# A change to a kernel

A Trainium2 kernel in raw Bass for eight cores. Each change is traced through the code before it is run; then its result is given, and at the end why.

## The inputs

From the reference program:

~~~python
kernel_name = 'mk_conv_preact_d2_conv_nchw8_758457'
_drawn_inputs = setup_inputs
def setup_inputs(seed: int = 0):
    np.random.seed(seed)
    _w = jnp.asarray
    def _rec_inputs():
        import jax
        import jax.numpy as jnp
        _gk = jax.random.key(seed)
        x = 1.508e-05 + 1 * jax.random.normal(jax.random.fold_in(_gk, 1), (8, 8, 1024, 1024), jnp.float32)
        return x
    x = _rec_inputs()
    def _L0_conv_setup():
        import jax, jax.numpy as jnp
        from jax import lax
        import numpy as np
        K = 13
        SIGMA = 6.0
        C = 8
        PAD = K // 2
        def _scipy_gaussian_kernel_2d(kernel_size: int, sigma: float) -> np.ndarray:
            radius = int(4.0 * sigma + 0.5)
            x = np.arange(-radius, radius + 1, dtype=np.float64)
            g1d = np.exp(-0.5 / (sigma * sigma) * x * x)
            g1d /= g1d.sum()
            delta = np.zeros(kernel_size, dtype=np.float64)
            delta[kernel_size // 2] = 1.0
            padded = np.pad(delta, radius, mode='symmetric')
            k1d = np.convolve(padded, g1d, mode='valid')
            k2d = np.outer(k1d, k1d)
            return k2d.astype(np.float32)
        key = jax.random.key(seed)
        x = jax.random.normal(key, (8, C, 1024, 1024), dtype=jnp.float32)
        k2d = _scipy_gaussian_kernel_2d(K, SIGMA)
        w = jnp.tile(jnp.asarray(k2d)[None, None], (C, 1, 1, 1))
        return {'x': x, 'w': w}
    _L0_conv_all = _L0_conv_setup()
    _L0_conv_in = {k: v for k, v in _L0_conv_all.items() if k in ('w', )}
    del _L0_conv_all
    def _L1_conv_setup():
        import jax, jax.numpy as jnp
        import numpy as np
        from jax import lax
        TEMPERATURE = 1.0
        def binarize(w, temperature=TEMPERATURE):
            replace = jnp.clip(w, -1.0, 1.0)
            mean = jnp.mean(jnp.abs(w), axis=(-1, -2, -3), keepdims=True)
            binary = jnp.sign(jnp.clip(w / max(temperature, 0.0), -1.0, 1.0))
            return (lax.stop_gradient(binary - replace) + replace) * mean
        key = jax.random.key(seed)
        k1, k2, k3 = jax.random.split(key, 3)
        x = jax.random.normal(k1, (16, 8, 1024, 1024), dtype=jnp.float32)
        weight = jax.random.normal(k2, (8, 8, 3, 3), dtype=jnp.float32)
        bias = jax.random.normal(k3, (8,), dtype=jnp.float32)
        return {'x': x, 'weight': weight, 'bias': bias}
    _L1_conv_all = _L1_conv_setup()
    _L1_conv_in = {k: v for k, v in _L1_conv_all.items() if k in ('weight', 'bias', )}
    del _L1_conv_all
    return {
        "x": x,
        "L0_conv_w": _L0_conv_in["w"],
        "L1_conv_weight": _L1_conv_in["weight"],
        "L1_conv_bias": _L1_conv_in["bias"],
    }
def setup_inputs(seed=0):
    import zlib
    import numpy as np
    out = dict(_drawn_inputs(seed))
    spreads = {}
    factors = {'L0_conv_w': 24.349}
    for name, (base, spread) in spreads.items():
        noise = np.random.default_rng([zlib.crc32(name.encode()), seed]).standard_normal(out[name].shape)
        drawn = base * np.exp(spread * noise) if base else spread * noise
        out[name] = jnp.asarray(drawn.astype(out[name].dtype))
    for name, factor in factors.items():
        out[name] = (out[name] * factor).astype(out[name].dtype)
    return out
~~~

## The kernel

This version passes the check below. Parts that the changes do not touch are left out, as marked.

~~~python
CORES, C, H, W = 8, 8, 1024, 1024
NCH = C
GROUP_CH = 2
NG = NCH // GROUP_CH
P = 128
K0, PAD0 = 13, 6
RB, CB = 16, 8
A_OUT, J_OUT = H // RB, W // CB
J_IN = J_OUT + 2
CH = CB // 2
P_HALF = RB * CH
SUB = 2
PAIRS = A_OUT // SUB
A_IN = A_OUT + 1
PARTS = 3
MID, DOWN, UP = range(PARTS)
BLK_W = 3 * P
NB = 2 * BLK_W
TAP_SPLIT = (RB - PAD0) * CB
NW = PARTS * BLK_W
XCOLS = A_IN * J_IN
EDGE = (H * W - (A_IN - 2) * RB * (J_IN - 3) * CB) // P
P_T = 8
A_T = SUB * P_T
TILES = PAIRS // P_T
CHUNKS = NCH * TILES
GROUP_CHUNKS = GROUP_CH * TILES
STEPS = PARTS * TILES
PIECES = 2 * TILES
PIECE_ROWS = [A_T // 2 * n for n in range(PIECES)] + [A_IN]
PX = P_T * J_IN
PY = P_T * J_OUT
ROW_ORDER = (1, 0)
NBN = 16
UNIT_STEPS = (0, 5, 1) * 5 + (2,)
WEIGHT_STEP = (8, 5)
RING = 6
LEAD = 4
Y_TILES = 3
SIGNS_CHUNK = CHUNKS - GROUP_CHUNKS
GSCALE = 16.0
WSCALE = 1024.0
EPS = 1e-5
WIN, STEP = 16, 14
NWIN = (H - WIN) // STEP + 1
UNITS = -(-NWIN // 2)
UN = 8
Y1_GAP = 17
FIRST_PIECES = ((slice(0, 1), slice(0, CB // 2)), (slice(0, 1), slice(CB // 2, CB)), (slice(1, 2), slice(0, CB)))
def build(nc, xb, edge, band, w0, centre, bias0, band1, band1_edge, w1, bias1, gmask, y1, y2):
    from contextlib import ExitStack
    from concourse import mybir
    F32, F16 = mybir.dt.float32, mybir.dt.float16
    ALU, ACT, AX = mybir.AluOpType, mybir.ActivationFunctionType, mybir.AxisListType
    def after(engine, signal, count):
        if count > 0:
            engine.wait_ge(signal, count)
    with ExitStack() as ctx:
        def sb(name, shape, dt=F32):
            return ctx.enter_context(nc.sbuf_tensor(name, shape, dt))
        def sem(name):
            return ctx.enter_context(nc.semaphore(name))
        acc = ctx.enter_context(nc.psum_tensor("acc", [P, 8, 512], F32))
        xs = [sb(f"x{s}", [P, XCOLS]) for s in range(3)]
        xv = [x[:].rearrange("p (a j) -> p a j", a=A_IN) for x in xs]
        mixed = sb("mixed", [P, 2 * PX])
        halves = sb("halves", [P, RING * 2 * PX], F16)
        hi = [halves[:, (2 * r) * PX:(2 * r + 1) * PX] for r in range(RING)]
        lo = [halves[:, (2 * r + 1) * PX:(2 * r + 2) * PX] for r in range(RING)]
        sides = sb("sides", [P, RING * PX], F16)
        PS = 4 * J_IN
        side_hi = [sides[:, 2 * r * PS:(2 * r + 1) * PS] for r in range(RING)]
        side_lo = [sides[:, (2 * r + 1) * PS:(2 * r + 2) * PS] for r in range(RING)]
        half = [sb(f"half{s}", [P, PY]) for s in range(2)]
        square_buf = sb("square_buf", [P, 2 * PY], F16)
        yst = sb("yst", [P, Y_TILES * SUB * PY])
        bandf = sb("bandf", [P, NB])
        weights = [sb(f"weights{s}", [P, 2 * NW], F16) for s in range(2)]
        whi = [w[:, 0:NW] for w in weights]
        wlo = [w[:, NW:] for w in weights]
        both = [w[:].rearrange("p (h n) -> p h n", h=2) for w in weights]
        ctr = sb("ctr", [P, 2 * P])
        edge_buf = sb("edge_buf", [P, 2 * GROUP_CH * EDGE])
        edges = [edge_buf[:, s * GROUP_CH * EDGE:(s + 1) * GROUP_CH * EDGE] for s in range(2)]
        w0_first, w0_rest = [t.rearrange("p (c k) -> p c k", k=K0 * K0) for t in (
            half[0][:, 0:GROUP_CH * K0 * K0], yst[:, 0:(NCH - GROUP_CH) * K0 * K0])]
        xbn = sb("xbn", [P, (2 * NBN + 1) * 6])
        mv, wmax, bias_c = sb("mv", [P, 2]), sb("wmax", [P, C]), sb("bias_c", [P, NCH])
        average = sb("average", [P, P])
        act_gate = sb("act_gate", [P, 1])
        vpart, dev, var, root, rroot, twice, rsig, sigma, total = [
            sb(n, [P, 1]) for n in ("vpart", "dev", "var", "root", "rroot", "twice", "rsig", "sigma",
                                    "total")]
        mean, unmean = [sb(n, [P, NG]) for n in ("mean", "unmean")]
        gain = [sb(f"gain{s}", [P, 1]) for s in range(2)]
        wgain = [sb(f"wgain{s}", [P, 1]) for s in range(2)]
        unscale, level, unlevel = [sb(n, [P, NCH]) for n in ("unscale", "level", "unlevel")]
        ysum, ysq = sb("ysum", [P, SUB * CHUNKS]), sb("ysq", [P, SUB * CHUNKS])
        UC = 2 * W
        JP = J_OUT + 2
        yin = [xs[2 * (s // 4)][:, (s % 4) * UC:(s % 4 + 1) * UC] for s in range(UN)]
        u_parts = [xs[1][:, s * 2 * CB * JP:(s + 1) * 2 * CB * JP].bitcast(F16)
                   .rearrange("p (w h c j) -> p w h c j", w=2, h=2, c=CB) for s in range(4)]
        u_nrm = [halves[:, s * 2 * UC:(s + 1) * 2 * UC].bitcast(F32) for s in range(2)]
        yout = [yst[:, s * UC:(s + 1) * UC] for s in range(3)] + [mixed[:, 0:UC]]
        NB1 = 3 * P
        b1f, pos = [xs[2][:, n * NB1:(n + 1) * NB1] for n in range(2)]
        NE1 = 3 * 2 * C
        edge1, edge_pos = [sb(n, [P, NE1]) for n in ("edge1", "edge_pos")]
        sign = sb("sign", [P, NB1], F16)
        w1s = sb("w1s", [P, C * 9])
        wabs, oscale, bias_p = sb("wabs", [P, 1]), sb("oscale", [P, 1]), sb("bias_p", [P, 1])
        mask = sb("mask", [P, NG])
        part_sums = sb("part_sums", [P, 2 * NCH])
        own, own_sums, moments = sb("own", [P, NCH]), sb("own_sums", [P, 2 * NCH]), sb("moments", [P, 2])
        sel = sb("sel", [P, NG])
        mean_x, mean_y, vr, rt, rrt, tw, rs, gain_y, shift_n = [
            sb(n, [P, 1]) for n in ("mean_x", "mean_y", "vr", "rt", "rrt", "tw", "rs", "gain_y", "shift_n")]
        piece_loaded = [[sem(f"piece_loaded{s}_{n}") for n in range(PIECES)] for s in range(3)]
        edge_loaded = [sem(f"edge_loaded{s}") for s in range(2)]
        band_loaded = sem("band_loaded")
        const_loaded, w0_first_loaded, w0_rest_loaded = [
            sem(n) for n in ("const_loaded", "w0_first_loaded", "w0_rest_loaded")]
        signs_loaded = sem("signs_loaded")
        average_ready, act_gate_ready = sem("average_ready"), sem("act_gate_ready")
        wmax_ready, dve_step = sem("wmax_ready"), sem("dve_step")
        part_mean_ready, mean_summed, mean_ready = sem("part_mean_ready"), sem("mean_summed"), sem("mean_ready")
        part_var_ready, var_summed = sem("part_var_ready"), sem("var_summed")
        var_ready, root_ready, gain_ready = sem("var_ready"), sem("root_ready"), sem("gain_ready")
        wgain_ready, centre_added, whi_ready, wlo_ready, weights_ready = (
            sem("wgain_ready"), sem("centre_added"), sem("whi_ready"), sem("wlo_ready"), sem("weights_ready"))
        mixed_ready, centred = sem("mixed_ready"), sem("centred")
        hi_ready, lo_ready = sem("hi_ready"), sem("lo_ready")
        side_ready = [sem(f"side_ready{r}") for r in range(RING)]
        part_done, half_ready, rows_ready, squared = (
            sem("part_done"), sem("half_ready"), sem("rows_ready"), sem("squared"))
        y_stored = [sem(f"y_stored{s}") for s in range(Y_TILES)]
        yin_loaded = [sem(f"yin_loaded{s}") for s in range(UN)]
        signs_ready, sums_ready, sums_done = sem("signs_ready"), sem("sums_ready"), sem("sums_done")
        vr_ready, rt_ready, tables_ready = sem("vr_ready"), sem("rt_ready"), sem("tables_ready")
        u_norm_ready, u_hi_ready, u_lo_ready = sem("u_norm_ready"), sem("u_hi_ready"), sem("u_lo_ready")
        first_hi_ready, first_lo_ready, first_split_ready = (
            sem("first_hi_ready"), sem("first_lo_ready"), sem("first_split_ready"))
        u_split_ready, u_conv_done = sem("u_split_ready"), sem("u_conv_done")
        added = [sem(f"added{s}") for s in range(UN)]
        stored = [sem(f"stored{s}") for s in range(4)]
        def part_rows(t):
            return t.rearrange("p (a j) -> p a j", j=J_IN)
        def part_source(n, part):
            if part == DOWN:
                return part_rows(mixed[:, n % 2 * PX:(n % 2 + 1) * PX])
            return x_rows(n, 1 if part == MID else 0)
        def x_rows(n, d):
            a = A_T * (n % TILES) + d
            return xv[n // TILES % 3][:, a:a + SUB * (P_T - 1) + 1:SUB, :]
        def y_rows(n, i):
            s = n % Y_TILES
            tile = yst[:, s * SUB * PY:(s + 1) * SUB * PY].rearrange("p (a j) -> p a j", j=J_OUT)
            return tile[:, i::SUB, :]
        def half_rows(n):
            return half[n % 2][:].rearrange("p (a j) -> p a j", j=J_OUT)
        def sums(part):
            return acc[:, 2 * part:2 * part + 2, :].rearrange("p b (a j) -> p (b a) j", j=J_OUT)
        mean_of_all, var_of_all = acc[:, 2 * PARTS, 0:1], acc[:, 2 * PARTS + 1, 0:1]
        mean_sums = acc[:, 2 * PARTS, 0:2 * NCH]
        def piece_of(k, n):
            return piece_loaded[k % 3][n], 16 * (k // 3 + 1)
        def tile_stored(n):
            return y_stored[n % Y_TILES], 16 * (n // Y_TILES + 1)
        def windows(u):
            return range(min(2, NWIN - 2 * u))
        def unit_added(u):
            return added[u % UN], u // UN + 1
        def unit_stored(u):
            twice = (u % 4 == 0) + (u == UNITS - 1)
            return stored[u % 4], 16 * (u // 4 + 1 + twice)
        block = ctx.enter_context(nc.Block())
        @block.sync
        def _(sp):
            def load_piece(k, n):
                cols = slice(PIECE_ROWS[n] * J_IN, PIECE_ROWS[n + 1] * J_IN)
                sp.dma_start(xs[k % 3][:, cols], xb[k, :, cols]).then_inc(piece_loaded[k % 3][n], 16)
            def load_w0(dst, k0, k1, loaded):
                sp.dma_start(dst, w0[k0:k1].partition_broadcast(P)).then_inc(loaded, 16)
            def load_band(k):
                after(sp, wlo_ready, k)
                sp.dma_start(bandf[:], band[k]).then_inc(band_loaded, 16)
            def load_edge(g):
                sp.dma_start(edges[g % 2], edge[g]).then_inc(edge_loaded[g % 2], 16)
            def stack_side(m):
                r = m % RING
                sp.wait_ge(hi_ready, m + 1)
                sp.dma_start(side_hi[r][P_HALF:P], hi[r][0:P_HALF, PS:]).then_inc(side_ready[r], 16)
                sp.wait_ge(lo_ready, m + 1)
                sp.dma_start(side_lo[r][P_HALF:P], lo[r][0:P_HALF, PS:]).then_inc(side_ready[r], 16)
            def store_tile(n):
                k, t = divmod(n, TILES)
                s, q = n % Y_TILES, RB * A_T * t
                tile = yst[:, s * SUB * PY:(s + 1) * SUB * PY]
                sp.wait_ge(rows_ready, SUB * (n + 1))
                rows = y1[k:k + 1, q:q + RB * A_T, :].rearrange("k (a r) w -> (k r) a w", r=RB)
                rows = rows.rearrange("r a (c j) -> r c a j", c=CB)
                rows = rows.rearrange("r c a j -> (r c) a j")
                sp.dma_start(rows, tile.rearrange("p (a j) -> p a j", a=A_T)).then_inc(y_stored[s], 16)
            def load_unit(u):
                s = u % UN
                if u >= UN:
                    sp.wait_ge(*unit_added(u - UN))
                for w in windows(u):
                    q = STEP * (2 * u + w)
                    sp.dma_start(yin[s][:, w * W:(w + 1) * W],
                                 y1[:, q:q + WIN, :].rearrange("c q w -> q c w")).then_inc(yin_loaded[s], 16)
            for n in range(PIECES):
                load_piece(0, n)
            load_edge(0)
            for n in range(PIECES):
                load_piece(1, n)
            load_w0(w0_first, 0, GROUP_CH, w0_first_loaded)
            load_band(0)
            sp.dma_start(ctr[:], centre).then_inc(const_loaded, 16)
            sp.dma_start(bias_c[:], bias0).then_inc(const_loaded, 16)
            load_w0(w0_rest, GROUP_CH, NCH, w0_rest_loaded)
            for n in range(PIECES - LEAD):
                load_piece(2, n)
            LEAD_U = UN
            FIRST_UNITS = range(PARTS * CHUNKS - LEAD, PARTS * CHUNKS)
            for m in range(-LEAD, PARTS * CHUNKS):
                ahead, part = divmod(m + LEAD, PARTS)
                k, t = divmod(ahead, TILES)
                if m % PARTS == UP and m >= PARTS:
                    store_tile(m // PARTS - 1)
                if m in FIRST_UNITS:
                    sp.wait_ge(*tile_stored(CHUNKS - TILES))
                    load_unit(FIRST_UNITS.index(m))
                if ahead < CHUNKS:
                    stack_side(m + LEAD)
                    if 0 <= m < LEAD:
                        load_piece(2, PIECES - LEAD + m)
                    if m == PARTS * SIGNS_CHUNK:
                        for dst, src in ((b1f, band1), (edge1[:], band1_edge), (w1s[:], w1), (bias_p[:], bias1),
                                         (mask[:], gmask)):
                            sp.dma_start(dst, src).then_inc(signs_loaded, 16)
                    if m == UP:
                        load_band(1)
                        load_edge(1)
                    if part in (MID, DOWN) and 1 <= ahead <= (NCH - 3) * TILES:
                        load_piece((ahead - 1) // TILES + 3, 2 * ((ahead - 1) % TILES) + part)
                    if t == 1 and part == UP and 1 <= k < NCH - 1:
                        load_band(k + 1)
                    g, first = divmod(ahead, GROUP_CHUNKS)
                    if first == 0 and part == UP and 1 <= g < NG - 1:
                        load_edge(g + 1)
            store_tile(CHUNKS - 1)
            sp.wait_ge(signs_ready, 1)
            for u in range(4, LEAD_U):
                load_unit(u)
            for n in range(CHUNKS - Y_TILES, CHUNKS):
                sp.wait_ge(*tile_stored(n))
            for u in range(LEAD_U, UNITS):
                load_unit(u)
            for s in range(4):
                sp.wait_ge(*unit_stored(UNITS - 4 + (s - UNITS) % 4))
        @block.gpsimd
        def _(pool):
            def mix(n, part):
                if part == DOWN:
                    k, t = divmod(n, TILES)
                    for i in range(2 * t, min(2 * t + 3, PIECES)):
                        pool.wait_ge(*piece_of(k, i))
                    after(pool, lo_ready, PARTS * (n - 2) + DOWN + 1)
                else:
                    pool.wait_ge(mixed_ready, 2 * n + 1)
                    after(pool, lo_ready, PARTS * (n - 2) + UP + 1)
                nc.gpsimd.tensor_tensor(part_source(n, part), x_rows(n, 2 if part == DOWN else 0), x_rows(n, 1),
                                        ALU.subtract).then_inc(mixed_ready, 1)
            nc.gpsimd.memset(average[:], 1.0 / P).then_inc(average_ready, 1)
            for n in range(CHUNKS):
                if n == 1:
                    pool.wait_ge(weights_ready, 1)
                mix(n, DOWN)
                if n % GROUP_CHUNKS == 0:
                    pool.wait_ge(part_mean_ready, n // GROUP_CHUNKS + 1)
                mix(n, UP)
        @block.tensor
        def _(pe):
            def average_means(g):
                pe.wait_ge(part_mean_ready, g + 1)
                nc.tensor.matmul(mean_of_all, average[:], mv[:, 0:1], start=True, stop=True).then_inc(mean_summed, 1)
            def average_vars(g):
                pe.wait_ge(part_var_ready, g + 1)
                nc.tensor.matmul(var_of_all, average[:], vpart[:], start=True, stop=True).then_inc(var_summed, 1)
            def full_blocks(m, starts, stops):
                n, part = divmod(m, PARTS)
                k, r = n // TILES, m % RING
                for wt, srcs in ((whi, (hi, lo)), (wlo, (hi,))):
                    for j in range(2):
                        for src in srcs:
                            for a in (0, 4):
                                w = part * BLK_W + j * P
                                mm = nc.tensor.matmul(sums(part)[:, a:a + 4, :], wt[k % 2][:, w:w + P],
                                                      part_rows(src[r])[:, a:a + 4, j:j + J_OUT],
                                                      start=starts and j == 0 and wt is whi and src is hi,
                                                      stop=stops and wt is wlo and j == 1)
                return mm
            def half_blocks(m, starts, stops):
                n, part = divmod(m, PARTS)
                k, r = n // TILES, m % RING
                w = part * BLK_W + 2 * P
                top, low = slice(0, P_HALF), slice(P_HALF, P)
                pe.wait_ge(side_ready[r], 32 * (m // RING + 1))
                for i, (wt, top_src, low_src) in enumerate(((whi, hi, side_hi), (whi, lo, side_lo),
                                                            (wlo, hi, side_hi))):
                    flags = dict(start=starts and i == 0, stop=stops and i == 2)
                    nc.tensor.matmul(sums(part)[:, 0:4, :], wt[k % 2][top, w:w + P],
                                     part_rows(top_src[r])[top, 0:4, 2:2 + J_OUT], **flags)
                    mm = nc.tensor.matmul(sums(part)[:, 4:8, :], wt[k % 2][low, w:w + P],
                                          part_rows(low_src[r])[low, :, 2:2 + J_OUT], **flags)
                return mm
            pe.wait_ge(average_ready, 1)
            average_means(0)
            average_vars(0)
            for m in range(PARTS * CHUNKS):
                n, part = divmod(m, PARTS)
                k, r = n // TILES, m % RING
                g, tile = divmod(n, GROUP_CHUNKS)
                if g + 1 < NG and (tile, part) == (GROUP_CHUNKS - 3, UP):
                    average_means(g + 1)
                if g + 1 < NG and (tile, part) == (GROUP_CHUNKS - 2, MID):
                    average_vars(g + 1)
                if part == MID:
                    after(pe, half_ready, n)
                    pe.wait_ge(weights_ready, k + 1)
                else:
                    after(pe, rows_ready, SUB * (n - 1) + part)
                pe.wait_ge(lo_ready, m + 1)
                if m % 2 == 0:
                    full_blocks(m, True, False)
                    mm = half_blocks(m, False, True)
                else:
                    half_blocks(m, True, False)
                    mm = full_blocks(m, False, True)
                mm.then_inc(part_done, 1)
            pe.wait_ge(signs_ready, 1)
            pe.wait_ge(half_ready, CHUNKS)
            pe.wait_ge(rows_ready, SUB * CHUNKS)
            pe.wait_ge(sums_ready, 1)
            nc.tensor.matmul(mean_sums, average[:], part_sums[:], start=True, stop=True).then_inc(sums_done, 1)
            def convolve(u, wins, halves=(0, 1), first_halves=False):
                for tap in (1, 0, 2):
                    wt = sign[:, tap * P:(tap + 1) * P]
                    if first_halves and tap != 1:
                        pe.wait_ge(first_split_ready, 1)
                    for win in wins:
                        for part in range(2):
                            src = u_parts[u % 4][:, win, part]
                            first, last = tap == 1 and part == 0, tap == 2 and part == 1
                            for half in halves:
                                if first_halves and tap == 1:
                                    pe.wait_ge((first_hi_ready, first_lo_ready)[part], half + 1)
                                out = acc[:, 4 * (u % 2) + 2 * win + half, :]
                                c0, c1 = 4 * half, 4 * half + 4
                                if tap == 0 and half == 0:
                                    nc.tensor.matmul(out[:, J_OUT:], wt, src[:, 0:3, 1:1 + J_OUT],
                                                     start=False, stop=False)
                                    mm = nc.tensor.matmul(out[:, 0:J_OUT], wt, src[:, CB - 1, 0:J_OUT],
                                                          start=False, stop=False)
                                elif tap == 2 and half == 1:
                                    nc.tensor.matmul(out[:, 0:3 * J_OUT], wt, src[:, 5:8, 1:1 + J_OUT],
                                                     start=False, stop=False)
                                    mm = nc.tensor.matmul(out[:, 3 * J_OUT:], wt, src[:, 0, 2:2 + J_OUT],
                                                          start=False, stop=last)
                                else:
                                    mm = nc.tensor.matmul(out, wt, src[:, c0 + tap - 1:c1 + tap - 1, 1:1 + J_OUT],
                                                          start=first, stop=last)
                return mm
            convolve(0, (0,), first_halves=True)
            pe.wait_ge(u_split_ready, 1)
            convolve(0, (1,)).then_inc(u_conv_done, 1)
            for u in range(1, UNITS):
                pe.wait_ge(u_split_ready, u + 1)
                if u >= 2:
                    pe.wait_ge(*unit_added(u - 2))
                if u + 1 < UNITS:
                    convolve(u, windows(u)).then_inc(u_conv_done, 1)
                else:
                    for half in range(2):
                        convolve(u, windows(u), (half,)).then_inc(u_conv_done, 1)
        @block.scalar
        def _(act):
            def take_root(g):
                act.wait_ge(var_ready, g + 1)
                nc.scalar.activation(root[:], var[:], ACT.Sqrt).then_inc(root_ready, 1)
            def centre(n):
                g = n // GROUP_CHUNKS
                act.wait_ge(mixed_ready, 2 * (n + 1))
                act.wait_ge(mean_ready, g + 1)
                src = part_source(n, MID)
                nc.scalar.activation(src, src, ACT.Identity, bias=unmean[:, g:g + 1]).then_inc(centred, 1)
            def high_part(m):
                n, part = divmod(m, PARTS)
                g = n // GROUP_CHUNKS
                if part == MID:
                    act.wait_ge(centred, n + 1)
                else:
                    act.wait_ge(mixed_ready, 2 * n + part)
                act.wait_ge(gain_ready, g + 1)
                after(act, part_done, m - RING + 1)
                nc.scalar.activation(part_rows(hi[m % RING]), part_source(n, part), ACT.Identity,
                                     scale=gain[g % 2][:]).then_inc(hi_ready, 1)
            def copy_half(n):
                k = n // TILES
                act.wait_ge(part_done, PARTS * n + MID + 1)
                after(act, rows_ready, SUB * (n - 1))
                nc.scalar.activation(half_rows(n), sums(MID), ACT.Identity, bias=level[:, k:k + 1],
                                     scale=unscale[:, k:k + 1]).then_inc(half_ready, 1)
            def square_rows(n, i):
                k, done = n // TILES, SUB * n + ROW_ORDER.index(i)
                junk = square_buf[:, done % 2 * PY:(done % 2 + 1) * PY].rearrange("p (a j) -> p a j", j=J_OUT)
                act.wait_ge(rows_ready, done + 1)
                after(act, squared, done - 1)
                nc.scalar.activation(junk, y_rows(n, i), ACT.Square, bias=unlevel[:, k:k + 1],
                                     accum_out=ysq[:, done:done + 1]).then_inc(squared, 1)
            def high_weights(k):
                act.wait_ge(wgain_ready, k + 1)
                act.wait_ge(centre_added, k + 1)
                after(act, part_done, STEPS * (k - 1))
                nc.scalar.activation(whi[k % 2][:, DOWN * BLK_W:], bandf[:], ACT.Identity,
                                     scale=wgain[k % 2][:]).then_inc(whi_ready, 1)
            act.wait_ge(act_gate_ready, 1)
            nc.scalar.activation(act_gate[:], act_gate[:], ACT.Sqrt)
            take_root(0)
            centre(0)
            high_part(0)
            high_weights(0)
            for m in range(1, LEAD):
                if m % PARTS == MID:
                    centre(m // PARTS)
                high_part(m)
            for n in range(CHUNKS):
                k, t = divmod(n, TILES)
                g, tile = divmod(n, GROUP_CHUNKS)
                for part in range(PARTS):
                    m = PARTS * n + part
                    if part == DOWN:
                        copy_half(n)
                    if part == DOWN and tile == GROUP_CHUNKS - 2 and g + 1 < NG:
                        take_root(g + 1)
                    if m + LEAD < PARTS * CHUNKS:
                        if (m + LEAD) % PARTS == MID:
                            centre((m + LEAD) // PARTS)
                        high_part(m + LEAD)
                    if k + 1 < NCH and m % STEPS == WEIGHT_STEP[(k + 1) % GROUP_CH] + 2:
                        high_weights(k + 1)
                    if part == MID and n >= 1:
                        square_rows(n - 1, 1)
                    if part == UP and n >= 1:
                        square_rows(n - 1, 0)
            square_rows(CHUNKS - 1, 1)
            square_rows(CHUNKS - 1, 0)
            def split_unit(u):
                v = u % UN
                nw = len(windows(u))
                act.wait_ge(yin_loaded[v], 32 * (u // UN) + 16 * nw)
                if u == 2:
                    act.wait_ge(first_lo_ready, 3)
                else:
                    act.wait_ge(u_lo_ready, u - 2)
                nc.scalar.activation(u_nrm[u % 2][:, 0:nw * W], yin[v][:, 0:nw * W], ACT.Identity, bias=shift_n[:],
                                     scale=gain_y[:]).then_inc(u_norm_ready, 1)
                if u >= 4:
                    act.wait_ge(*unit_added(u - 4))
                act.wait_ge(u_norm_ready, u - 1)
                nc.scalar.activation(u_parts[u % 4][:, 0:nw, 0, :, 1:1 + J_OUT],
                                     u_nrm[u % 2].rearrange("p (w c j) -> p w c j", w=2, c=CB)[:, 0:nw],
                                     ACT.Identity).then_inc(u_hi_ready, 1)
            def first_high(u, ws, cs, ready):
                dst = u_parts[u][:, ws, 0, cs, 1:1 + J_OUT]
                src = yin[u].rearrange("p (w c j) -> p w c j", c=CB, j=J_OUT)[:, ws, cs]
                nc.scalar.activation(dst, src, ACT.Identity, bias=shift_n[:], scale=gain_y[:]).then_inc(ready, 1)
            def window_borders(u, w, lows, ready):
                dst = u_parts[u][:, w]
                act.wait_ge(first_lo_ready, lows)
                nc.scalar.activation(dst[:, :, CB - 1, 0:1], dst[:, :, 0, 1:2], ACT.Identity)
                nc.scalar.activation(dst[:, :, 0, J_OUT + 1:J_OUT + 2],
                                     dst[:, :, CB - 1, J_OUT:J_OUT + 1], ACT.Identity).then_inc(ready, 1)
            def borders(u):
                dst = u_parts[u % 4][:, 0:len(windows(u))]
                act.wait_ge(u_lo_ready, u)
                nc.scalar.activation(dst[:, :, :, CB - 1, 0:1], dst[:, :, :, 0, 1:2], ACT.Identity)
                nc.scalar.activation(dst[:, :, :, 0, J_OUT + 1:J_OUT + 2],
                                     dst[:, :, :, CB - 1, J_OUT:J_OUT + 1], ACT.Identity).then_inc(u_split_ready, 1)
            def store_unit(u):
                act.wait_ge(*unit_added(u))
                out, q = yout[u % 4], 2 * STEP * u + 1
                if u == 0:
                    act.dma_start(y2[0:WIN - 1, :, :].rearrange("r c e -> (r c) e"),
                                 out[0:P - C, 0:W]).then_inc(stored[0], 16)
                    act.dma_start(y2[WIN - 1:WIN - 1 + STEP, :, :].rearrange("r c e -> (r c) e"),
                                 out[C:P - C, W:]).then_inc(stored[0], 16)
                elif len(windows(u)) == 2:
                    act.dma_start(y2[q:q + 2 * STEP, :, :].rearrange("(w r) c e -> (r c) w e", w=2),
                                 out[C:P - C, :].rearrange("p (w e) -> p w e", w=2)).then_inc(stored[u % 4], 16)
                else:
                    for half in range(2):
                        cols = slice(half * W // 2, (half + 1) * W // 2)
                        act.wait_ge(added[u % UN], u // UN + 1 + half)
                        act.dma_start(y2[q:H, :, cols].rearrange("r c e -> (r c) e"),
                                     out[C:P, cols]).then_inc(stored[u % 4], 16)
            act.wait_ge(vr_ready, 1)
            nc.scalar.activation(rt[:], vr[:], ACT.Sqrt, scale=-1.0).then_inc(rt_ready, 1)
            act.wait_ge(tables_ready, 1)
            act.wait_ge(yin_loaded[0], 32)
            for ws, cs in FIRST_PIECES:
                first_high(0, ws, cs, first_hi_ready)
            window_borders(0, 0, 2, first_split_ready)
            act.wait_ge(yin_loaded[1], 32)
            first_high(1, slice(0, 2), slice(0, CB), u_hi_ready)
            window_borders(0, 1, 3, u_split_ready)
            for u in range(2, UNITS):
                split_unit(u)
                borders(u - 1)
                if u >= 4:
                    store_unit(u - 4)
            borders(UNITS - 1)
            for u in range(UNITS - 4, UNITS):
                store_unit(u)
        @block.vector
        def _(dve):
            steps = [0]
            def link(ins):
                steps[0] += 1
                ins.then_inc(dve_step, 1)
                dve.wait_ge(dve_step, steps[0])
            def x_stats(g, start, stop):
                for unit in range(start, stop):
                    c, n = divmod(unit, NBN)
                    k = GROUP_CH * g + c
                    a0, a1 = 1 + 4 * n, min(1 + 4 * (n + 1), A_IN - 1)
                    for i in range(PIECES):
                        if (a0 if n else 0) <= PIECE_ROWS[i] < a1:
                            dve.wait_ge(*piece_of(k, i))
                    last = nc.vector.bn_stats(xbn[:, unit * 6:(unit + 1) * 6], xv[k % 3][:, a0:a1, 1:J_IN - 2])
                    if unit == GROUP_CH * NBN - 1:
                        link(last)
            def edge_stats(g):
                dve.wait_ge(edge_loaded[g % 2], 16 * (g // 2 + 1))
                nc.vector.bn_stats(xbn[:, 2 * NBN * 6:], edges[g % 2])
            def x_mean_parts(g):
                nc.vector.bn_aggr(mv[:], xbn[:]).then_inc(part_mean_ready, 1)
            def x_var_parts(g):
                dve.wait_ge(mean_summed, g + 1)
                link(nc.vector.tensor_tensor(dev[:], mean_of_all, mv[:, 0:1], ALU.subtract))
                nc.vector.tensor_scalar(vpart[:], dev[:], dev[:], mv[:, 1:2], ALU.mult,
                                        ALU.add).then_inc(part_var_ready, 1)
                nc.vector.tensor_scalar(unmean[:, g:g + 1], mean_of_all, -1.0, None, ALU.mult)
                nc.vector.tensor_scalar(mean[:, g:g + 1], mean_of_all, 1.0, None, ALU.mult).then_inc(mean_ready, 1)
                dve.wait_ge(mean_ready, g + 1)
            def x_gain(g):
                dve.wait_ge(var_summed, g + 1)
                nc.vector.tensor_scalar(var[:], var_of_all, 1.0, EPS, ALU.mult, ALU.add).then_inc(var_ready, 1)
                dve.wait_ge(root_ready, g + 1)
                link(nc.vector.reciprocal(rroot[:], root[:]))
                link(nc.vector.tensor_scalar(twice[:], var[:], rroot[:], root[:], ALU.mult, ALU.add))
                nc.vector.tensor_scalar(sigma[:], twice[:], 0.5, None, ALU.mult)
                link(nc.vector.reciprocal(rsig[:], twice[:]))
                nc.vector.tensor_scalar(gain[g % 2][:], rsig[:], 2.0 * GSCALE, None, ALU.mult).then_inc(gain_ready, 1)
                dve.wait_ge(gain_ready, g + 1)
            def largest_weight(src, k0, k1, loaded):
                dve.wait_ge(loaded, 16)
                nc.vector.tensor_reduce(wmax[:, k0:k1], src, AX.X, ALU.max,
                                        apply_absolute_value=True).then_inc(wmax_ready, 1)
            def weight_scale(k):
                g = k // GROUP_CH
                link(nc.vector.tensor_scalar(total[:], wmax[:, k:k + 1], sigma[:], 1.0 / WSCALE, ALU.add, ALU.mult))
                nc.vector.reciprocal(wgain[k % 2][:], total[:]).then_inc(wgain_ready, 1)
                nc.vector.tensor_scalar(level[:, k:k + 1], mean[:, g:g + 1], bias_c[:, k:k + 1], None, ALU.add)
                nc.vector.tensor_scalar(unscale[:, k:k + 1], total[:], 1.0 / GSCALE, None, ALU.mult)
                nc.vector.tensor_scalar(unlevel[:, k:k + 1], mean[:, g:g + 1], bias_c[:, k:k + 1], -1.0,
                                        ALU.add, ALU.mult)
                dve.wait_ge(wgain_ready, k + 1)
            def add_centre(k):
                dve.wait_ge(band_loaded, 16 * (k + 1))
                bands = bandf[:].rearrange("p (t b o) -> p t b o", t=2, b=3)
                taps = ctr[:].rearrange("p (b o) -> p b o", b=2)
                for part, cols in ((UP, slice(0, TAP_SPLIT)), (DOWN, slice(TAP_SPLIT, P))):
                    f = bands[:, part - DOWN, 0:2, cols]
                    last = nc.vector.scalar_tensor_tensor(out=f, in0=taps[:, :, cols], scalar=sigma[:], in1=f,
                                                          op0=ALU.mult, op1=ALU.add)
                last.then_inc(centre_added, 1)
            def low_weights(k):
                dve.wait_ge(whi_ready, k + 1)
                nc.vector.scalar_tensor_tensor(out=wlo[k % 2][:, DOWN * BLK_W:], in0=bandf[:], scalar=wgain[k % 2][:],
                                               in1=whi[k % 2][:, DOWN * BLK_W:], op0=ALU.mult,
                                               op1=ALU.subtract).then_inc(wlo_ready, 1)
            def mix_weights(k):
                dve.wait_ge(wlo_ready, k + 1)
                out, t1, t0 = [both[k % 2][:, :, i * BLK_W:(i + 1) * BLK_W] for i in (MID, DOWN, UP)]
                nc.vector.tensor_tensor(out, t0, t1, ALU.add).then_inc(weights_ready, 1)
            def low_half(m):
                n, part = divmod(m, PARTS)
                g = n // GROUP_CHUNKS
                dve.wait_ge(hi_ready, m + 1)
                nc.vector.scalar_tensor_tensor(out=part_rows(lo[m % RING]), in0=part_source(n, part),
                                               scalar=gain[g % 2][:], in1=part_rows(hi[m % RING]), op0=ALU.mult,
                                               op1=ALU.subtract).then_inc(lo_ready, 1)
            def finish_rows(n, i, part):
                k, done = n // TILES, SUB * n + ROW_ORDER.index(i)
                dve.wait_ge(half_ready, n + 1)
                dve.wait_ge(part_done, PARTS * n + part + 1)
                if part == DOWN and n >= Y_TILES:
                    dve.wait_ge(squared, SUB * (n - Y_TILES + 1))
                    dve.wait_ge(*tile_stored(n - Y_TILES))
                nc.vector.scalar_tensor_tensor(out=y_rows(n, i), in0=sums(part), scalar=unscale[:, k:k + 1],
                                               in1=half_rows(n), op0=ALU.mult, op1=ALU.add,
                                               accum_out=ysum[:, done:done + 1]).then_inc(rows_ready, 1)
            def prepare_signs():
                dve.wait_ge(signs_loaded, 16 * 5)
                for raw, plus in ((b1f, pos), (edge1[:], edge_pos[:])):
                    link(nc.vector.tensor_scalar(plus, raw, 0.0, None, ALU.is_gt))
                    link(nc.vector.tensor_scalar(raw, raw, 0.0, None, ALU.is_lt))
                nc.vector.tensor_tensor(edge_pos[:], edge_pos[:], edge1[:], ALU.subtract)
                link(nc.vector.tensor_tensor(sign[:], pos, b1f, ALU.subtract))
                rows = sign[:].rearrange("p (t r c) -> p t r c", t=3, r=WIN)[:, :, 0:WIN:WIN - 1, :]
                nc.vector.tensor_tensor(rows, rows, edge_pos[:].rearrange("p (t r c) -> p t r c", t=3, r=2), ALU.add)
                link(nc.vector.tensor_reduce(wabs[:], w1s[:], AX.X, ALU.add, apply_absolute_value=True))
                nc.vector.tensor_scalar(oscale[:], wabs[:], 1.0 / (C * 9 * GSCALE), None, ALU.mult).then_inc(signs_ready, 1)
            def own_group():
                for c in range(GROUP_CH):
                    nc.vector.tensor_scalar(own[:, c::GROUP_CH], mask[:], float(P) / (GROUP_CH * H * W), None, ALU.mult)
                link(nc.vector.tensor_tensor(sel[:], mean[:], mask[:], ALU.mult))
                link(nc.vector.tensor_reduce(mean_x[:], sel[:], AX.X, ALU.add))
                link(nc.vector.tensor_tensor(mean_x[:], mean_x[:], bias_p[:], ALU.add))
# ... lines 633 to 659 left out
            def low_windows(u, ws, cs, ready):
                src = u_nrm[u % 2].rearrange("p (w c j) -> p w c j", w=2, c=CB)[:, ws, cs]
                dst = u_parts[u % 4]
                nc.vector.tensor_tensor(dst[:, ws, 1, cs, 1:1 + J_OUT], src, dst[:, ws, 0, cs, 1:1 + J_OUT],
                                        ALU.subtract).then_inc(ready, 1)
            def normalise_windows(u, ws):
                cols = slice(ws.start * W, ws.stop * W)
                link(nc.vector.tensor_scalar(u_nrm[u][:, cols], yin[u][:, cols], gain_y[:], shift_n[:],
                                             ALU.mult, ALU.add))
            def u_low_half(u):
                dve.wait_ge(u_hi_ready, u)
                low_windows(u, slice(0, len(windows(u))), slice(0, CB), u_lo_ready)
            def add_banks(u, b0, b1):
                cols = slice(b0 * W // 2, b1 * W // 2)
                bank = 4 * (u % 2)
                nc.vector.scalar_tensor_tensor(
                    out=yout[u % 4][:, cols], in0=acc[:, bank + b0:bank + b1, :].rearrange("p b e -> p (b e)"),
                    scalar=oscale[:], in1=yin[u % UN][:, cols], op0=ALU.mult, op1=ALU.add).then_inc(added[u % UN], 1)
            nc.vector.memset(act_gate[:], 1.0).then_inc(act_gate_ready, 1)
            x_stats(0, 0, NBN)
# ... lines 680 to 697 left out
            for n in range(CHUNKS):
                k, t = divmod(n, TILES)
                g, tile = divmod(n, GROUP_CHUNKS)
                for part in range(PARTS):
# ... lines 702 to 713 left out
                    if next_stats and step == PARTS * TILES - 1:
                        edge_stats(g + 1)
                    if next_stats and part != MID and step < len(UNIT_STEPS):
                        x_stats(g + 1, sum(UNIT_STEPS[:step]), sum(UNIT_STEPS[:step + 1]))
                    if m + LEAD < PARTS * CHUNKS:
# ... lines 719 to 733 left out
            dve.wait_ge(tables_ready, 1)
            dve.wait_ge(yin_loaded[0], 32)
            for n, (ws, cs) in enumerate(FIRST_PIECES):
                if cs.start == 0:
                    normalise_windows(0, ws)
                dve.wait_ge(first_hi_ready, n + 1)
                low_windows(0, ws, cs, first_lo_ready)
            dve.wait_ge(yin_loaded[1], 32)
            normalise_windows(1, slice(0, 2))
            u_low_half(1)
            for n in range(CHUNKS - Y_TILES, CHUNKS):
                dve.wait_ge(*tile_stored(n))
            for u in range(UNITS):
                if u + 2 < UNITS:
                    u_low_half(u + 2)
                dve.wait_ge(u_conv_done, u + 1)
                if u >= 4:
                    dve.wait_ge(*unit_stored(u - 4))
                if u + 1 < UNITS:
                    add_banks(u, 0, 4)
                else:
                    add_banks(u, 0, 1)
                    dve.wait_ge(u_conv_done, u + 2)
                    add_banks(u, 1, 2)
def layouts(x, w0, w1, bias):
# ... lines 759 to 763 left out
    r0, r1, c0, c1 = RB, RB * (A_IN - 1), CB, CB * (J_IN - 2)
    y0, y1, x0, x1 = PAD0, PAD0 + H, PAD0, PAD0 + W
    rest = [xp[:, :, y0:r0, x0:x1], xp[:, :, r1:y1, x0:x1], xp[:, :, r0:r1, x0:c0], xp[:, :, r0:r1, c1:x1]]
    rest = np.concatenate([r.reshape(CORES * NCH, -1) for r in rest], axis=1)
    edge = rest.reshape(CORES * NG, GROUP_CH, P, EDGE).transpose(0, 2, 1, 3)
# ... lines 769 to 776 left out
    centre = centre.reshape(P, 2 * P).astype(np.float32)
    ri, ci, tap, ro, co = np.meshgrid(*[np.arange(n) for n in (WIN, C, 3, WIN, C)], indexing="ij")
    dy = ri - ro + 1
    ok = (dy >= 0) & (dy < 3)
    band1 = np.zeros(ok.shape, w1.dtype)
    band1[ok] = w1[co[ok], ci[ok], dy[ok], tap[ok]]
    band1_edge = np.zeros((WIN, C, 3, 2, C), w1.dtype)
    band1_edge[0, :, :, 0] = w1[:, :, 0].transpose(1, 2, 0)
    band1_edge[WIN - 1, :, :, 1] = w1[:, :, 2].transpose(1, 2, 0)
    gmask = (np.arange(NG)[None, :] == (np.arange(P) % C // GROUP_CH)[:, None]).astype(np.float32)
    return {
        "xb": blocks.reshape(CORES, NCH, P, XCOLS), "edge": edge.reshape(CORES, NG, P, GROUP_CH * EDGE),
        "band": band, "w0": w0.reshape(C, K0 * K0), "centre": centre,
        "bias0": np.tile(bias, (P, 1)), "band1": band1.reshape(P, 3 * P), "band1_edge": band1_edge.reshape(P, 3 * 2 * C),
        "w1": np.tile(w1.reshape(C, C * 9), (WIN, 1)), "bias1": np.tile(bias.reshape(C, 1), (WIN, 1)),
        "gmask": gmask,
    }
def kernel(x, L0_conv_w, L1_conv_weight, L1_conv_bias):
# ... lines 795 to 802 left out
    for name, a in laid.items():
        for core in range(CORES):
            in_maps[core]["in_" + name] = np.ascontiguousarray(a[core] if name in split else a)
        one = in_maps[0]["in_" + name]
        args.append(nc.dram_tensor("in_" + name, one.shape, mybir.dt.from_np(one.dtype), kind="ExternalInput").ap())
    F32 = mybir.dt.float32
    y1 = nc.dram_tensor("y1", (C, H + Y1_GAP, W), F32, kind="Internal").ap()
    y2 = nc.dram_tensor("y2", (H, C, W), F32, kind="ExternalOutput").ap()
    build(nc, *args, y1, y2)
    r = run_bass_kernel_spmd(nc, in_maps, core_ids=list(range(CORES)))
    out = np.stack([np.asarray(r.results[core]["y2"]) for core in range(CORES)]).reshape(CORES, H, C, CB, J_OUT)
    return np.ascontiguousarray(out.transpose(0, 2, 1, 4, 3)).reshape(CORES, C, H, W)
~~~

## The check

Each version is built for the chip and then run in the instruction-level simulator with its race detector on. The run must end, and the outputs must be finite and agree with the reference within bounds. A version can fail by a data race, a semaphore race, a deadlock, NaN or inf, wrong values, a read of memory that it has not written, or a refusal by the build. The simulator fills memory that was never written with NaN and refuses most reads of bytes that still belong to an earlier tile. The race detector takes semaphore waits and drains, with what follows from them, as order. Queue order serves between TensorE's matmuls and transposes, except in the row-tile case below; on another engine it does not order a compute instruction's write after an earlier compute instruction's read, whatever the distance. It also counts as data races, when nothing orders them, two engines on one PSUM bank and 32-partition quadrant, reads included; two matmuls from different row tiles of one tiling mode into one bank and quadrant; and two Pool instructions in which different Q7 cores both read or both write the same 16 partitions, the cores being counted from each operand's start partition. A wait on an engine's compute instruction covers its earlier compute instructions. Most reads of SBUF or PSUM bytes last written under another tensor's name are refused, padding included.

## Change 1, to the kernel above

~~~diff
--- before.py
+++ after.py
@@ -45,6 +45,7 @@
 NWIN = (H - WIN) // STEP + 1
 UNITS = -(-NWIN // 2)
 UN = 8
+SHARED = (WIN - STEP) * C
 Y1_GAP = 17
 FIRST_PIECES = ((slice(0, 1), slice(0, CB // 2)), (slice(0, 1), slice(CB // 2, CB)), (slice(1, 2), slice(0, CB)))
 def build(nc, xb, edge, band, w0, centre, bias0, band1, band1_edge, w1, bias1, gmask, y1, y2):
@@ -135,6 +136,7 @@
         part_done, half_ready, rows_ready, squared = (
             sem("part_done"), sem("half_ready"), sem("rows_ready"), sem("squared"))
         y_stored = [sem(f"y_stored{s}") for s in range(Y_TILES)]
+        rows_loaded = [sem(f"rows_loaded{s}") for s in range(UN)]
         yin_loaded = [sem(f"yin_loaded{s}") for s in range(UN)]
         signs_ready, sums_ready, sums_done = sem("signs_ready"), sem("sums_ready"), sem("sums_done")
         vr_ready, rt_ready, tables_ready = sem("vr_ready"), sem("rt_ready"), sem("tables_ready")
@@ -169,6 +171,10 @@
             return y_stored[n % Y_TILES], 16 * (n // Y_TILES + 1)
         def windows(u):
             return range(min(2, NWIN - 2 * u))
+        def unit_rows(u):
+            return rows_loaded[u % UN], 32 * (u // UN - 1) + 16 * len(windows(u))
+        def unit_shared(u):
+            return yin_loaded[u % UN], 32 * (u // UN) + 16 * len(windows(u))
         def unit_added(u):
             return added[u % UN], u // UN + 1
         def unit_stored(u):
@@ -203,13 +209,25 @@
                 rows = rows.rearrange("r c a j -> (r c) a j")
                 sp.dma_start(rows, tile.rearrange("p (a j) -> p a j", a=A_T)).then_inc(y_stored[s], 16)
             def load_unit(u):
-                s = u % UN
-                if u >= UN:
-                    sp.wait_ge(*unit_added(u - UN))
                 for w in windows(u):
                     q = STEP * (2 * u + w)
-                    sp.dma_start(yin[s][:, w * W:(w + 1) * W],
-                                 y1[:, q:q + WIN, :].rearrange("c q w -> q c w")).then_inc(yin_loaded[s], 16)
+                    sp.dma_start(yin[u][:, w * W:(w + 1) * W],
+                                 y1[:, q:q + WIN, :].rearrange("c q w -> q c w")).then_inc(yin_loaded[u], 16)
+            def load_new_rows(u):
+                s = u % UN
+                sp.wait_ge(*unit_added(u - UN))
+                if u > UN:
+                    sp.wait_ge(*unit_shared(u - UN + 1))
+                for w in windows(u):
+                    q = STEP * (2 * u + w)
+                    sp.dma_start(yin[s][SHARED:, w * W:(w + 1) * W],
+                                 y1[:, q + WIN - STEP:q + WIN, :].rearrange("c q w -> q c w")).then_inc(rows_loaded[s], 16)
+            def copy_shared_rows(u):
+                s = u % UN
+                sp.wait_ge(*unit_rows(u))
+                for w in windows(u):
+                    before = yin[(u - 1) % UN][P - SHARED:, W:] if w == 0 else yin[s][P - SHARED:, 0:W]
+                    sp.dma_start(yin[s][0:SHARED, w * W:(w + 1) * W], before).then_inc(yin_loaded[s], 16)
             for n in range(PIECES):
                 load_piece(0, n)
             load_edge(0)
@@ -256,8 +274,12 @@
                 load_unit(u)
             for n in range(CHUNKS - Y_TILES, CHUNKS):
                 sp.wait_ge(*tile_stored(n))
-            for u in range(LEAD_U, UNITS):
-                load_unit(u)
+            for u in range(UN, UNITS):
+                load_new_rows(u)
+                if u >= UN + 2:
+                    copy_shared_rows(u - 2)
+            copy_shared_rows(UNITS - 2)
+            copy_shared_rows(UNITS - 1)
             for s in range(4):
                 sp.wait_ge(*unit_stored(UNITS - 4 + (s - UNITS) % 4))
         @block.gpsimd
~~~

### Trace

1. The diff, in order.
 - `SHARED = (WIN - STEP) * C` = 2·8 = 16 partitions.
 - `rows_loaded`: eight new semaphores.
 - `unit_rows`, `unit_shared`: thresholds on `rows_loaded[u % UN]` and `yin_loaded[u % UN]`.
 - `load_unit`: loses its `unit_added` wait and indexes `yin[u]`, `yin_loaded[u]`.
 - `load_new_rows`: loads partitions 16..127 of a slot from `y1`.
 - `copy_shared_rows`: an SBUF to SBUF DMA, partitions 112..127 of the previous window into 0..15.
 - The sync tail: loop over u = 8..36, copies two units behind, two copies at the end.

2. Constants. NWIN = 1008//14 + 1 = 73, UNITS = 37, UN = 8. `windows(u)` has two entries for u ≤ 35 and one for u = 36. Slots 0..3 lie in `xs[0]`, slots 4..7 in `xs[2]`, 2048 columns each.

3. Are the bytes right? A window puts row q, channel c at partition 8q + c. Partitions 112..127 hold rows 14 and 15 of a window, which are rows 0 and 1 of the next one since STEP is 14. `y1[:, q + WIN - STEP:q + WIN, :]` is rows q+2..q+15, 14·8 = 112 partitions, matching `yin[s][SHARED:, ...]`. The copy is [16, 1024] on both sides. For w = 0 the source is window 1 of unit u-1, and for w = 1 it is window 0 of the same slot. Unit 36 copies only from unit 35's window 1. Values and shapes agree.

4. Is `load_unit` still called only for u < 8? The callers are `FIRST_UNITS.index(m)`, 0..3, and `range(4, LEAD_U)`, 4..7. Removing the `if u >= UN` wait and the modulo alters nothing there. Each `yin_loaded[u]` reaches 32.

5. Counts on `rows_loaded`. u = 8: slot 0, 32·0 + 32 = 32. u = 20: slot 4, 32·1 + 32 = 64, after u = 12 gave 32. u = 36: slot 4, 32·3 + 16 = 112; units 12, 20, 28 give 96 and the last gives 16. Unit u+8 adds only after `copy_shared_rows(u)` waited for the full count at trip u+2, so no increment of a later unit can fill an earlier wait.

6. Counts on `yin_loaded`. ScalarE waits for `32 * (u // UN) + 16 * nw`: 64 for u = 8, being 32 from `load_unit(0)` and 32 from two copies. For u = 36: 128 + 16 = 144, and slot 4 gets 32 four times plus 16. Does this count still stand for partitions 16..127? Sync issues the copies after `sp.wait_ge(*unit_rows(u))`, so the count follows the row loads too.

7. Overwrites. `load_new_rows(u)` writes slot s after `unit_added(u - UN)`; that add reads the old unit on VectorE, after the convolution and ScalarE's read. The remaining old reader is the copy of unit u-7, which reads partitions 112..127 of this slot. `sp.wait_ge(*unit_shared(u - UN + 1))` covers it: u = 15 waits for unit 8, `yin_loaded[0]` ≥ 64; u = 16 waits for unit 9. At u = 8 the next unit is 1, loaded straight from `y1`, so skipping the wait loses nothing. The w = 1 copy reads its own slot and finishes before ScalarE's wait on `yin_loaded`, hence before `unit_added`.

8. Could Sync block for ever? Trip u waits for the add of unit u-8. VectorE's add of u-8 comes after `u_low_half(u - 6)`, which needs the copy of u-6, issued at trip u-4. Trip 16 needs the add of 8, which needs unit 10, copied at trip 12. `unit_shared(u - 7)` is issued at trip u-5. Stores on ScalarE follow the splits by four units: the add of 8 waits for the store of 4, issued after `split_unit(8)`. No cycle.

9. Who orders each copy's source against its writer? For u = 9 and above, the w = 0 source was written by `load_new_rows(u - 1)`, and Sync waited for `unit_rows(u - 1)` in the preceding copy. The w = 1 source is covered by `unit_rows(u)` itself.

10. The first copy differs: `copy_shared_rows(8)` reads `yin[7][112:, W:]`, written by the second DMA of `load_unit(7)`, whose increment goes to `yin_loaded[7]`. Which wait has Sync made on that semaphore? The waits before it, after `load_unit(7)`:
 - `tile_stored(29..31)`: stores of `y1`;
 - trip 8: `unit_added(0)`;
 - trip 9: `unit_added(1)`, `unit_shared(2)`, which is `yin_loaded[2]` ≥ 32;
 - trip 10: `unit_added(2)`, `unit_shared(3)`, which is `yin_loaded[3]` ≥ 32;
 - the copy's own `unit_rows(8)`: `rows_loaded[0]` ≥ 32.
 None names `yin_loaded[7]`. The wait that would, `unit_shared(7)`, stands at trip 14.

11. Does it follow indirectly? `unit_added(2)` is VectorE's add of unit 2, preceded by `u_low_half(4)`, which waits `u_hi_ready` ≥ 4. That comes from `split_unit(4)`, which on ScalarE follows waits on `yin_loaded` 0 to 4 only. TensorE has reached unit 2 by `u_split_ready` ≥ 3. `split_unit(7)` is not required by any of them.

12. Could queue order stand in? Both DMAs are issued from Sync. The Trainium skill's DMA page says that two DMAs through one engine or queue are not ordered for a read of what the first wrote, and that the reader must wait on the first one's completion semaphore. Nor does `rows_loaded[0]` from later DMAs help: completion is not FIFO per issuing engine. So the write of `yin[7][112:128, 1024:2048]` and its read by the first copy have no order.

13. The left-out lines of `tables` and of VectorE's loop come before `tables_ready` or inside the chunk loop. The Sync program is printed whole, and the VectorE and ScalarE waits between `tables_ready` and `unit_added(2)` are all printed, so the gap in step 10 does not hang on a hidden line; a hidden wait for unit 7 before the tables is not shown.

14. Weighing. Geometry, counts, overwrites and progress hold. The one fault found is the boundary from directly loaded units to copied ones: unit 7's window 1 is read by DMA with no wait on its load. In simulated time the load has probably long landed, so values would likely be right, but the missing order is there on every schedule. The forecast is a data race in SBUF between `load_unit(7)` and `copy_shared_rows(8)`.

Verdict before the run: it fails with a data race (chance of passing: 12 in 100).

### Result

The version failed with a data race.

~~~text
RaceCondition: Single-core race (core 0)
READ(x2) without proper synchronization with prior op WRITE(x2) that updates yin_loaded7 to 32, but this READ only waited on yin_loaded7 >= 0. Both are SDMA packets (numbered per (queue, engine) ring, over the whole run, in the order their producers registered them): prior is packets on HWDGE queue of SP (qSPDynamicHW) engines 0,1,2,3,4,5,6,7,8,9,10,11,12,13,14,15 (#324 on engine 0); current is packets on HWDGE queue of SP (qSPDynamicHW) engines 0,1,2,3,4,5,6,7,8,9,10,11,12,13,14,15 (#331 on engine 0): the two DMAs spray these bytes over their engines differently (or the simulator does not kno [cut]
Prior Instruction I-612 :  SP DMACopy out=[dt.float32@x2_set+7168:[[8450, 128], [1, 1], [1, 1024]]] in=[dt.float32@y1_set+215040:[[1024, 16], [1065984, 8], [1, 1024]]] queue=qSPDynamicHW mode=Copy oob_is_err=True cce_op=AluOpType.bypass single_packet=False ant_dge_precooked=False  update:S[yin_loaded7]+=16
Current Instruction I-628 :  SP DMACopy wait:S[rows_loaded0]>=32 out=[dt.float32@x0_set:[[8450, 16], [1, 1024]]] in=[dt.float32@x2_set+953568:[[8450, 16], [1, 1024]]] queue=qSPDynamicHW mode=Copy oob_is_err=True cce_op=AluOpType.bypass single_packet=False ant_dge_precooked=False  update:S[yin_loaded0]+=16
~~~

## Trying a fix

Step 10 found this fault. I-612, the window 1 load of `load_unit(7)`, raises `yin_loaded7` to 32. I-628, the first DMA of `copy_shared_rows(8)`, reads those bytes (953568 = 112·8450 + 7168) after waiting only for `rows_loaded0` >= 32. The copy needs `unit_shared(7)` first.

~~~diff
--- before.py
+++ after.py
@@ -226,4 +226,6 @@
                 s = u % UN
                 sp.wait_ge(*unit_rows(u))
+                if u == UN:
+                    sp.wait_ge(*unit_shared(u - 1))
                 for w in windows(u):
                     before = yin[(u - 1) % UN][P - SHARED:, W:] if w == 0 else yin[s][P - SHARED:, 0:W]
~~~

At u = 8 Sync now waits for `yin_loaded[7]` >= 32, the full count of both loads of unit 7, before the copy. Later copies already have `unit_rows(u - 1)` behind them. The loads are issued earlier and depend on nothing later, so the wait cannot block. The next increment of that semaphore comes from `copy_shared_rows(15)`, after the wait. The remaining risk is a second race hidden by the first; the overwrite waits appear complete. Chance of passing: 92 in 100.

The patched version passed the check.

The run confirms that the added wait closes the reported race and that no other fault hid behind it in the simulator; the patched version was not run on a chip. The patch cures the fault: the copy is now issued after both loads of unit 7. All shared-row copies stay. At trip 10 Sync may pause for those loads before its later DMAs. The printed lines show no other place to mend.

## Why change 1 failed

The rule is on the Trainium skill's DMA page: a shared queue does not order a DMA that reads what an earlier one wrote, so the issuing engine must wait for the earlier one's completion semaphore.

Before the change no DMA read `yin`; its printed readers were engines, which waited on `yin_loaded` directly or through `u_conv_done`.

By that page a chip gives no order here either, so stale rows are possible; how often they would occur is not known (not run).

The trace in hindsight. Steps 10, 11 and 12 decided it and hold: the direct waits, the indirect path and the queue rule. Step 13 left open a hidden wait for unit 7 in the lines left out; the race report settles that no such wait ordered this read. Step 14's "values would likely be right" remains a guess. The pass of the patched version agrees with steps 5 to 9 on counts, overwrites and progress.

To carry over. When a change makes a DMA read SBUF that another DMA filled, list the issuing engine's waits before the first such read, with what follows from them, and check the trip where the source still comes from the old loader and its other semaphore.
